# A change to a kernel

A Trainium2 kernel in raw Bass. Each change is traced through the code before it is run; then its result is given, and at the end why.

## The inputs

From the reference program:

~~~python
kernel_name = 'mk_xattn_ffn_d1_seqx_r8_200a4c'
~~~

The reference program's inputs, by name, type and shape:

~~~text
x: float32 [4, 256, 128]
ctx_1024: float32 [4, 256, 128]
L0_ffn_gate_w: float32 [128, 8]
L0_ffn_gate_b: float32 [8]
L0_ffn_w1: float32 [8, 128, 512]
L0_ffn_w3: float32 [8, 128, 512]
L0_ffn_w2: float32 [8, 512, 128]
~~~

## The kernel

This version passes the check below. Parts that the changes do not touch are left out, as marked.

~~~python
from contextlib import ExitStack
import numpy as np
import concourse.bass as bass
from concourse import mybir
P = 128
BATCH, SEQ, D = 4, 256, 128
HEADS, HEAD_DIM = 16, 8
EXPERTS, FFN, TOP_K = 8, 512, 2
EPS = 1e-5
TILES = BATCH * SEQ // P
TPB = SEQ // P
GROUPS = HEADS // 4
ROWS = 32
QK_COLS = 3 * HEAD_DIM
MAX_COL = QK_COLS + 4
# ... lines 16 to 19 left out
SCORE_COLS = SEQ + P
FT = FFN // P
TOKENS = BATCH * SEQ
SLOTS = P
SLOT_TILES = TOP_K * TOKENS // SLOTS + EXPERTS - 1
SEEN = TOKENS - SEQ
EARLY = -(-(TOP_K * SEEN - EXPERTS * (SLOTS - 1)) // SLOTS)
LATER = SLOT_TILES - EARLY
PAD_TILES = SLOT_TILES - TOP_K * TOKENS // SLOTS
PADS = EXPERTS + PAD_TILES
SLOT_ROWS = EXPERTS * TOKENS + PAD_TILES * SLOTS
WEIGHT_COL, TARGET_COL = D, D + 1
# ... lines 32 to 38 stand in the diff
        bits = np.ascontiguousarray(a, np.float32).view(np.uint32).astype(np.uint64)
        return ((bits + 0x800) & 0xFFFFF000).astype(np.uint32).view(np.float32)
    slope = np.cumprod(np.full(HEADS, 2.0 ** (-8.0 / HEADS), np.float32), dtype=np.float32)
    token = np.arange(SEQ, dtype=np.float32).reshape(TPB, P).T[:, :, None]
    q = np.zeros((P, TPB, HEADS, 8), np.float32)
    k = np.zeros((P, TPB, HEADS, 8), np.float32)
# ... lines 45 to 49 left out
    p = np.arange(P)
    fold = (p[:, None] % VHIGH == np.arange(VHIGH)) & (p[:, None] < VROWS)
    return np.concatenate([np.eye(P), np.where(p[None, :] > p[:, None], -1e30, 0.0),
                           np.where(p[:, None] > p[None, :], -1e30, 0.0),
                           q.reshape(P, -1), k.reshape(P, -1), fold], 1).astype(np.float32)
# ... lines 55 to 61 stand in the diff
    shared = np.concatenate([first_slot, full.reshape(-1), begun.reshape(-1),
                             up_to.reshape(-1), np.arange(LATER)]).astype(np.float32)
    targets = (p[:, None, None] * TILES * TOP_K + np.arange(TILES)[None, :, None] * TOP_K
               + np.arange(TOP_K)[None, None, :]).astype(np.int32).view(np.float32)
    unused = TOKENS * TOP_K + p[:, None] * PADS + np.arange(PADS)[None, :]
    unused = unused.astype(np.int32).view(np.float32)
    return np.concatenate([before, np.broadcast_to(shared, (P, shared.size)),
                           targets.reshape(P, -1), unused], 1)
def build(nc, x, ctx_in, gate_w, gate_b, w2, up_w, consts, route, out, slots, results):
# ... lines 71 to 74 left out
    with ExitStack() as stack:
        def sb(name, shape, dt=F32):
            return stack.enter_context(nc.sbuf_tensor(name, shape, dt))
        def sem(name):
            return stack.enter_context(nc.semaphore(name))
# ... lines 80 to 87 left out
        x_in = tokens[:, 0].rearrange("p (t d) -> p t d", d=D)
        x_norm = tokens[:, 1].rearrange("p (t d) -> p t d", d=D)
# ... lines 90 to 100 left out
        stats = sb("stats", [P, TILES * 2])
        veps = sb("veps", [P, TILES])
        power = sb("power", [P, TILES])
        rstd = sb("rstd", [P, TILES])
        qk_t = sb("qk_t", [P, GROUPS, 2, SEQ], F32R)
# ... lines 106 to 111 stand in the diff
        p_high = [[sb(f"p_high{i}{h}", [P, 2, SCORE_COLS], F32R) for h in range(2)]
                  for i in range(2)]
        p_low = [[sb(f"p_low{i}{h}", [P, 2, SCORE_COLS], F32R) for h in range(2)]
                 for i in range(2)]
        o_t = sb("o_t", [VROWS, GROUPS, SEQ])
        r_den = sb("r_den", [P, TPB, HALF])
        attn = sb("attn", [P, TPB, HALF, HEAD_DIM])
        x_mid = sb("x_mid", [P, TILES, D])
        pads = sb("pads", [P, PADS, ROW])
        xm = sb("xm", [P, TILES, TOP_K, ROW])
        xt = sb("xt", [P, TOKENS])
        logits = sb("logits", [P, TILES, EXPERTS])
        top = sb("top", [P, TILES, 8])
        rest = sb("rest", [P, TILES, EXPERTS])
        before_b = sb("before_b", [P, P], BF16)
        ones_b = sb("ones_b", [P, P], BF16)
        chosen = sb("chosen", [P, TILES, EXPERTS], BF16)
        best = sb("best", [P, TILES, 8])
# ... lines 130 to 137 stand in the diff
        both_places = sb("both_places", [P, TILES])
        place_i = sb("place_i", [P, TILES, TOP_K], I32)
# ... lines 140 to 159 left out
        banks = stack.enter_context(nc.psum_tensor("banks", [P, 8, 512], F32))
# ... lines 161 to 163 left out
        misc = banks[:, 7]
# ... lines 165 to 168 left out
        at = P
        first_slot = rc[:, at:at + EXPERTS]
# ... lines 171 to 175 left out
        at += LATER
        targets = rc[:, at:at + TILES * TOP_K].rearrange("p (t k) -> p t k", k=TOP_K)
        unused = rc[:, at + TILES * TOP_K:]
        def round_logits(r):
            lo, hi = ROUNDS[r]
# ... lines 181 to 187 stand in the diff
        first_s1 = ((s1, banks[:, 5:7]), (banks[:, 2:4], s1), (banks[:, 5:7], s1))
        by_sums = pv[:, SEQ:SEQ + TPB * VROWS].rearrange("p (t c) -> p t c", t=TPB)
        in_misc = misc[:, 0:TPB * VROWS].rearrange("p (t c) -> p t c", t=TPB)
        def diagonal(bank):
            return bank.rearrange("p (a b) -> p a b", b=SEQ)[:, :, 0:P]
# ... lines 193 to 202 left out
        pads_in = sem("pads_in")
# ... lines 204 to 206 left out
        y_in = [sem(f"y_in{i}") for i in range(TILES // TPB)]
        out_sem = sem("out_sem")
        dve_chain = sem("dve_chain")
# ... lines 210 to 230 left out
        x_norm_ready = sem("x_norm_ready")
        x_copied = sem("x_copied")
        x_turned = sem("x_turned")
        x_kept = sem("x_kept")
        logits_done = sem("logits_done")
        logits_kept = sem("logits_kept")
        logits_shifted = sem("logits_shifted")
        gate_exp = sem("gate_exp")
        chosen_ready = sem("chosen_ready")
        ranked = sem("ranked")
        ranks_kept = sem("ranks_kept")
        placed = sem("placed")
# ... lines 243 to 259 left out
        LAST = BATCH - 1
        @block.sync
        def _(sp):
            tiled = lambda a: a.rearrange("(n p) d -> p n d", p=P)
            sp.dma_start(x_in[:, 0:TPB], tiled(x)[:, 0:TPB]).then_inc(first_in, 16)
            sp.dma_start(k_in[:], tiled(ctx_in)[:, 0:TPB]).then_inc(k_loaded, 16)
            sp.dma_start(v_in[:], tiled(ctx_in)[:, 0:TPB]).then_inc(v_loaded, 16)
            sp.dma_start(x_in[:, TPB:], tiled(x)[:, TPB:]).then_inc(rest_in, 16)
            sp.dma_start(gate_sb[:], gate_w).then_inc(gate_in, 16)
            sp.dma_start(bias_sb[:], gate_b.partition_broadcast(P)).then_inc(gate_in, 16)
            def load_keys(b):
                sp.wait_ge(k_nat_ready, b)
                sp.dma_start(k_in[:], tiled(ctx_in)[:, ds(TPB * b, TPB)]).then_inc(k_loaded, 16)
            def load_values(b):
                sp.wait_ge(v_ready[0], b)
                sp.wait_ge(v_ready[1], b)
                sp.dma_start(v_in[:], tiled(ctx_in)[:, ds(TPB * b, TPB)]).then_inc(v_loaded, 16)
            sp.dma_start(rc[:], route).then_inc(route_in, 16)
            def fill_pads(experts):
                for e in experts:
                    sp.dma_start(slots[e * TOKENS:(e + 1) * TOKENS, :]
# ... lines 281 to 286 stand in the diff
            fill_pads(range(EXPERTS // 2))
            load_keys(2)
            fill_pads(range(EXPERTS // 2, EXPERTS))
            sp.dma_start(slots[EXPERTS * TOKENS:, :].rearrange("(n p) c -> p n c", p=P),
# ... lines 291 to 301 stand in the diff
                                          max_val=SLOT_ROWS - SLOTS)
                    sp.dma_start(xs[:, t, :], slots[ds(first, SLOTS), :]).then_inc(xs_in[t], 16)
            def load_up(t):
                if t >= UP_BUFFERS:
                    sp.wait_ge(up_done, t - UP_BUFFERS + 1)
                first = sp.value_load(tile_weights[0:1, t:t + 1], min_val=0,
                                      max_val=(EXPERTS - 1) * UP_ROWS)
                sp.dma_start(w_up[t % UP_BUFFERS][:], up_w[ds(first, UP_ROWS), :]
# ... lines 310 to 319 stand in the diff
            load_slots(range(EARLY, EARLY + 3))
            for t in range(EARLY + 1, SLOT_TILES):
                load_up(t)
# ... lines 323 to 326 left out
            sp.wait_ge(y_out, 16 * SLOT_TILES)
            for i, ts in enumerate(pieces):
                sp.dma_start(y_all[:, ts], parts[:, ts]).then_inc(y_in[i], 16)
            for i, ts in enumerate(pieces):
                sp.wait_ge(y_summed, i + 1)
                sp.dma_start(tiled(out)[:, ts], y_sum[:, ts]).then_inc(out_sem, 16)
            sp.wait_ge(out_sem, 16 * len(pieces))
        @block.tensor
        def _(pe):
            for s in (*pv_done, *pv_turned):
                pe.sem_inc(s, 1)
            def stack_group(g, bank):
                for nat, at in ((q_nat, 0), (k_nat, SEQ)):
                    for t in range(TPB):
                        src = nat[:, t * HEADS + 4 * g:t * HEADS + 4 * g + 4, :]
# ... lines 342 to 393 left out
            def turn_values(grp, to):
                for t in range(TPB):
                    for i in range(2):
                        last = nc.tensor.matmul(to[:, t, i * VHIGH:(i + 1) * VHIGH],
# ... lines 398 to 407 stand in the diff
                lo, hi = ROUNDS[r]
                for t in range(lo, hi):
                    last = nc.tensor.matmul(round_logits(r)[:, t - lo, :],
                                            xt[:, t * P:(t + 1) * P], gate_sb[:],
                                            start=True, stop=True, skip_group_check=True)
                last.then_inc(logits_done, 1)
            def rank(r):
                lo, hi = ROUNDS[r]
                ranks = round_ranks(r)
                nc.tensor.matmul(ranks[:, 0:hi - lo, :].rearrange("p t e -> p (t e)"), before_b[:],
                                 chosen[:, lo:hi].rearrange("p t e -> p (t e)"),
                                 start=True, stop=False, skip_group_check=True)
                for t in range(lo, hi):
                    last = nc.tensor.matmul(
                        ranks[:, t + 1 - lo:, :], ones_b[:],
                        chosen[:, t, :].unsqueeze(1).broadcast_to([P, hi - t, EXPERTS]),
                        start=False, stop=t == hi - 1, skip_group_check=True)
                last.then_inc(ranked, 1)
# ... lines 426 to 447 left out
            pe.wait_ge(stack_kept, GROUPS)
# ... lines 449 to 465 left out
            def sequence(b, last_one):
                for g in range(GROUPS):
                    n = 4 * b + g
                    more = [not last_one or g + ahead < GROUPS for ahead in range(4)]
                    if more[1]:
                        pe.wait_ge(q_max_ready, n + 2)
# ... lines 472 to 479 stand in the diff
                    if more[1] and not more[3]:
# ... lines 481 to 488 stand in the diff
                        scores_for_maxima((g + 3) % GROUPS, 0)
                    pe.wait_ge(pv_kept, after(n))
                    if g == 0:
                        pe.wait_ge(attn_done[1], after(b))
                    if g == 2 and not last_one:
                        pe.wait_ge(attn_done[0], after(b + 1))
                    if last_one and g == 2:
                        pe.wait_ge(q_max_ready, GROUPS * BATCH)
# ... lines 497 to 501 left out
                    if more[3] and g % 2:
                        pe.wait_ge(max_done[1], n + 3)
                        pe.wait_ge(stack_kept, n + 4)
                        scores_for_maxima((g + 3) % GROUPS, 0)
# ... lines 506 to 518 stand in the diff
                        scores_for_exp((g + 1) % GROUPS, 1)
                    pe.wait_ge(low_done[1], n + 1)
                    values(g, 1)
                    if more[3]:
                        pe.wait_ge(max_done[0], n + 4)
# ... lines 524 to 544 stand in the diff
                    pe.wait_ge(xst_done, t)
                nc.tensor.transpose(xs_ps, xs[:, t, 0:D], ident).then_inc(xs_turned, 1)
# ... lines 547 to 570 left out
            for b in range(LAST):
                sequence(b, False)
            sequence(LAST, True)
# ... lines 574 to 596 stand in the diff
                up(t)
            down(EARLY - 2)
            keep_clock(10)
# ... lines 600 to 606 stand in the diff
                    up(t)
                if t + 1 < SLOT_TILES:
                    turn_slots(t + 1)
                if t > EARLY:
                    down(t - 1)
        @block.scalar
        def _(act):
# ... lines 614 to 627 left out
            def exponentials(g, half, n):
# ... lines 629 to 632 left out
                src = s2[half][:, :, 0:SCORE_COLS]
# ... lines 634 to 645 left out
            def sequence(b, last_one):
                for g in range(GROUPS):
# ... lines 648 to 650 left out
                    elif g % 2 and not last_one:
                        exponentials(g + 1, 0, n + 1)
                        keep_sums(g, b, n)
                        keep_stack(g, misc, n + GROUPS + 1)
                        exponentials(g + 1, 1, n + 1)
                    else:
# ... lines 657 to 672 stand in the diff
                nc.scalar.activation(xt[:, lo * P:hi * P], misc[:, 0:(hi - lo) * P],
                                     ACT.Copy).then_inc(x_kept, 1)
            def copy_x(b):
# ... lines 676 to 682 stand in the diff
                nc.scalar.activation(ratio[:, lo:hi], ratio[:, lo:hi], ACT.Exp)\
                    .then_inc(gate_exp, 1)
# ... lines 685 to 694 left out
            for b in range(LAST):
                sequence(b, False)
            sequence(LAST, True)
            keep_slots(0)
# ... lines 699 to 708 stand in the diff
                silu_gate(t)
            keep_slots(EARLY)
            for t in range(EARLY, SLOT_TILES):
# ... lines 712 to 715 left out
        def _(pool):
            pool_steps = [0]
            def link(ins):
                pool_steps[0] += 1
                ins.then_inc(pool_chain, 1)
                pool.wait_ge(pool_chain, pool_steps[0])
# ... lines 722 to 724 left out
            def low_keys():
                nc.gpsimd.tensor_tensor(k_rows[:, :, 1, :].bitcast(F32R), k_src,
                                        k_rows[:, :, 0, :], ALU.subtract).then_inc(k_nat_ready, 1)
# ... lines 728 to 741 left out
            def value_columns(b, grp):
                pool.wait_ge(v_loaded, 16 * b + 16)
                for low in (False, True):
                    for t in range(TPB):
                        for i, dst in enumerate(parts(t, grp, low)):
                            at = (2 * grp + i) * 4 * HEAD_DIM
                            src = v_in[:, t, at:at + 4 * HEAD_DIM]\
# ... lines 749 to 765 left out
            def inverse_root(tiles, count):
                pool.wait_ge(var_ready, count)
                nc.gpsimd.tensor_tensor(rstd[:, tiles], veps[:, tiles], power[:, tiles], ALU.pow)\
                    .then_inc(rstd_ready, 1)
# ... lines 770 to 788 left out
            def scatter(t):
                for k in range(TOP_K):
                    nc.gpsimd.indirect_dma_start(
                        out=slots, out_offset=bass.IndirectOffsetOnAxis(place_i[:, t, k:k + 1], 0),
                        in_=xm[:, t, k, :], in_offset=None)\
                        .then_inc(slots_out[t * P // SEEN], 16)
# ... lines 795 to 826 stand in the diff
                nc.gpsimd.indirect_dma_start(
                    out=results, out_offset=bass.IndirectOffsetOnAxis(
# ... lines 829 to 831 left out
        def _(dve):
# ... lines 833 to 835 left out
            def link(ins):
                steps[0] += 1
                ins.then_inc(dve_chain, 1)
                dve.wait_ge(dve_chain, steps[0])
            var = stats[:].rearrange("p (t c) -> p t c", c=2)[:, :, 1]
            def tile_sums(src, tiles):
                for t in tiles:
                    last = nc.vector.bn_stats(bn[:, t, :], src[:, t, :])
                link(last)
            def moments(tiles, scale):
                for t in tiles:
                    last = nc.vector.bn_aggr(stats[:, 2 * t:2 * t + 2], bn[:, t, :])
                link(last)
# ... lines 849 to 855 stand in the diff
            dve.wait_ge(const_in, 16)
            nc.vector.tensor_copy(q_nat[:, :, QK_COLS:ROWS], q_const)
            nc.vector.tensor_copy(cb[:].rearrange("p a n -> p (a n)"), cf[:, 0:3 * P])\
                .then_inc(masks_ready, 1)
# ... lines 860 to 876 stand in the diff
                if half == 0 and not (isinstance(count, int) and count == 1):
                    dve.wait_ge(max_split, count - 1)
                dve.wait_ge(s1_done[half], count)
                hs = slice(2 * half, 2 * half + 2)
                nc.vector.tensor_reduce(neg_max[:, 0, hs], s1[:, :, 0:P], AX.X, ALU.max,
                                        negate=True)
                return nc.vector.tensor_reduce(neg_max[:, 1, hs], s1[:, :, P:P + SEQ], AX.X,
                                               ALU.max, negate=True).then_inc(max_done[half], 1)
            def split_maxima(count):
                if not (isinstance(count, int) and count == 1):
# ... lines 887 to 893 stand in the diff
            def place_maxima(g, count):
                dve.wait_ge(max_turned, count)
                dve.wait_ge(stack_kept, count)
                nc.vector.tensor_tensor(q_max_t[:, g, :], misc[:, 0:SEQ],
                                        qk_t[:, g, 0, :].bitcast(F32), ALU.add)\
# ... lines 899 to 933 left out
            link(x_normalised(range(7, TILES)))
# ... lines 935 to 943 stand in the diff
                dve.wait_ge(gate_in, 32)
                nc.vector.tensor_copy(before_b[:], rc[:, 0:P])
                nc.vector.memset(picks[:], 0.0)
                nc.vector.memset(best[:], NEVER)
                link(nc.vector.tensor_copy(xm[:, :, :, TARGET_COL].bitcast(I32),
# ... lines 949 to 952 left out
            def wide(r):
                lo, hi = ROUNDS[r]
                return slice(lo, hi), [P, hi - lo, EXPERTS]
            def keep_logits(r):
                ts, shape = wide(r)
                dve.wait_ge(logits_done, r + 1)
                nc.vector.tensor_tensor(logits[:, ts], round_logits(r),
                                        bias_sb[:].unsqueeze(1).broadcast_to(shape), ALU.add)\
                    .then_inc(logits_kept, 1)
            def choose(r):
                ts, shape = wide(r)
                lo, hi = ROUNDS[r]
                dve.wait_ge(logits_kept, r + 1)
# ... lines 966 to 972 stand in the diff
                for t in range(lo, hi):
# ... lines 974 to 999 stand in the diff
                                        ALU.add).then_inc(ranks_kept, 1)
                dve.wait_ge(ranks_kept, r + 1)
                nc.vector.tensor_tensor(own_place[:, ts], place[:, r, 0:hi - lo], chosen[:, ts],
                                        ALU.mult)
                link(nc.vector.tensor_tensor(at_best[:, ts], place[:, r, 0:hi - lo],
# ... lines 1005 to 1014 stand in the diff
                link(nc.vector.tensor_tensor(over[:], up_to,
                                             n_each[:].unsqueeze(1).broadcast_to(square), ALU.mult))
                link(nc.vector.tensor_reduce(n_up_to[:], over[:], AX.X, ALU.add))
                link(nc.vector.tensor_tensor(
                    passed[:, 0:count], n_up_to[:].unsqueeze(1).broadcast_to(shape),
# ... lines 1020 to 1022 left out
                nc.vector.tensor_scalar(tile_weights[:, first:first + count],
                                        tile_expert[:, 0:count], float(EXPERTS - 1), float(FFN),
                                        ALU.min, ALU.mult).then_inc(table_ready, 1)
                link(nc.vector.tensor_tensor(passed[:, 0:count], passed[:, 0:count],
                                             step[:].unsqueeze(1).broadcast_to(shape), ALU.mult))
                link(nc.vector.tensor_reduce(tile_first[:, 0:count], passed[:, 0:count], AX.X,
                                             ALU.add))
                nc.vector.scalar_tensor_tensor(tile_row[:, first:first + count],
                                               tile_first[:, 0:count], float(SLOTS),
# ... lines 1032 to 1038 stand in the diff
                link(nc.vector.tensor_reduce(n_tiles[:], over[:], AX.X, ALU.add))
                link(nc.vector.tensor_scalar(step[:], n_tiles[:], -1.0, float(EXPERTS), ALU.mult,
                                             ALU.add))
                list_tiles(n_tiles, 0, EARLY, 1)
                dve.wait_ge(rows_ready, 1)
                link(nc.vector.tensor_tensor(n_left[:], n_tiles[:], n_up_to[:], ALU.subtract))
                link(nc.vector.tensor_scalar(n_left[:], n_left[:], float(EARLY), 0.0, ALU.add,
                                             ALU.max))
                link(nc.vector.tensor_tensor(picks[:, 0:EXPERTS], n_left[:], n_tiles[:], ALU.min))
                nc.vector.tensor_scalar(first_row[:], tile_no, picks[:, 0:1], float(SLOTS),
                                        ALU.add, ALU.mult)
# ... lines 1050 to 1056 stand in the diff
                link(nc.vector.tensor_tensor(n_left[:], n_tiles[:], picks[:, 0:EXPERTS],
# ... lines 1058 to 1087 stand in the diff
                        finish_heads(b, g // 2, by_sums)
                        last = add_residual(b, g // 2)
# ... lines 1090 to 1109 stand in the diff
                if t >= 2:
                    dve.wait_ge(down_done, t - 1)
                nc.vector.tensor_tensor(hid[t % 2][:], silu[t % 2][:], u_ps[t % 2], ALU.mult)\
                    .then_inc(mul_done, 1)
            def result(t):
                dve.wait_ge(down_done, t + 1)
                nc.vector.tensor_scalar(y[:, t, :], y_ps, xs[:, t, WEIGHT_COL:WEIGHT_COL + 1],
                                        None, ALU.mult).then_inc(y_done, 1)
            for b in range(BATCH):
# ... lines 1119 to 1137 stand in the diff
                if t > EARLY:
                    result(t - 1)
            for i in range(TILES // TPB):
                ts = slice(i * TPB, (i + 1) * TPB)
# ... lines 1142 to 1168 left out
~~~

## The check

Each version is built for the chip and then run in the instruction-level simulator with its race detector on. The run must end, and the outputs must be finite and agree with the reference within bounds. A version can fail by a data race, a semaphore race, a deadlock, NaN or inf, wrong values, a read of memory that it has not written, or a refusal by the build. The simulator fills memory that was never written with NaN and refuses most reads of bytes that still belong to an earlier tile.

## Change 1, to the kernel above

~~~diff
--- before.py
+++ after.py
@@ -32,7 +32,7 @@
 ROW = D + 2
 UP_BUFFERS = 6
 UP_ROWS = D * 2 * FFN // SEQ
-ROUNDS = ((0, 4), (4, 6), (6, 8))
+ROUNDS = tuple((TPB * b, TPB * (b + 1)) for b in range(BATCH))
 NEVER = 3e38
 def constants():
     def high(a):
@@ -55,7 +55,7 @@
 def routing_constants():
     p = np.arange(P)
     before = (p[:, None] < p[None, :]).astype(np.float32)
-    first_slot = np.arange(EXPERTS) * TOKENS + 1
+    first_slot = np.arange(EXPERTS) * TOKENS
     full = first_slot[:, None] + (np.arange(EXPERTS)[None, :] + 1) * SLOTS
     begun = first_slot[:, None] + np.arange(EXPERTS)[None, :] * SLOTS
     up_to = np.arange(EXPERTS)[:, None] >= np.arange(EXPERTS)[None, :]
@@ -106,6 +106,7 @@
         q_max_t = sb("q_max_t", [P, GROUPS, SEQ], F32R)
         neg_max = sb("neg_max", [P, TPB, 4])
         max_nat = sb("max_nat", [P, TPB, 4, ROWS])
+        nothing = sb("nothing", [P, 1])
         zeros = sb("zeros", [P, TPB * D])
         v_pad = sb("v_pad", [P, TPB * HEADS * VROWS + VROWS], F32R)
         probs = [sb(f"probs{i}", [P, 2, SCORE_COLS]) for i in range(2)]
@@ -130,8 +131,9 @@
         others = sb("others", [P, TILES, EXPERTS])
         is_best = sb("is_best", [P, TILES, EXPERTS])
         ratio = sb("ratio", [P, TILES])
-        share = sb("share", [P, TILES])
-        place = sb("place", [P, len(ROUNDS), TILES + 1, EXPERTS])
+        bottom = sb("bottom", [P, TILES])
+        limits = sb("limits", [P, 3])
+        place = sb("place", [P, len(ROUNDS), TPB + 1, EXPERTS])
         own_place = sb("own_place", [P, TILES, EXPERTS])
         best_place = sb("best_place", [P, TILES])
         at_best = sb("at_best", [P, TILES, EXPERTS])
@@ -181,7 +183,7 @@
             return misc[:, SEQ:SEQ + (hi - lo) * EXPERTS].rearrange("p (t e) -> p t e", e=EXPERTS)
         def round_ranks(r):
             lo, hi = ROUNDS[r]
-            bank = banks[:, 0] if r == 1 else misc
+            bank = banks[:, 0] if r == BATCH - 2 else misc
             return bank[:, SEQ:SEQ + (hi - lo + 1) * EXPERTS]\
                 .rearrange("p (t e) -> p t e", e=EXPERTS)
         k_rows = k_nat[:, :, 0:QK_COLS].rearrange("p n (r c) -> p n r c", c=HEAD_DIM)
@@ -281,6 +283,10 @@
                                  .rearrange("(n p) c -> p n c", p=P),
                                  pads[:, e:e + 1].broadcast_to([P, TOKENS // SLOTS, ROW]))\
                         .then_inc(pads_in, 16)
+            def copy_x(b):
+                sp.wait_ge(x_norm_ready, b + 1)
+                ts = slice(TPB * b, TPB * (b + 1))
+                sp.dma_start(xm[:, ts, 1, 0:D], xm[:, ts, 0, 0:D]).then_inc(x_copied, 16)
             load_keys(1)
             load_values(1)
             sp.wait_ge(pads_ready, 1)
@@ -291,11 +297,14 @@
                          pads[:, EXPERTS:]).then_inc(pads_in, 16)
             load_values(2)
             load_keys(3)
+            copy_x(0)
             load_values(3)
             for e in range(EXPERTS):
                 sp.dma_start(w_down[:, e * FFN:(e + 1) * FFN].rearrange("p (j d) -> p j d", d=D),
                              w2.rearrange("(n p) d -> p n d", p=P)[:, e * FT:(e + 1) * FT])\
                     .then_inc(w_in, 16)
+            copy_x(1)
+            copy_x(2)
             def load_slots(tiles):
                 for t in tiles:
                     first = sp.value_load(tile_row[0:1, t:t + 1], min_val=0,
@@ -310,10 +319,12 @@
                              .rearrange("(p a) c -> p (a c)", p=P))\
                     .then_inc(up_in[t % UP_BUFFERS], 16)
             sp.wait_ge(rows_ready, 1)
-            for t in range(EARLY):
+            for t in range(2):
                 load_up(t)
             sp.wait_ge(slots_out[0], 16 * TOP_K * SEEN // P)
             load_slots(range(EARLY))
+            for t in range(2, EARLY):
+                load_up(t)
             sp.wait_ge(rows_ready, 2)
             load_up(EARLY)
             sp.wait_ge(slots_out[1], 16 * TOP_K * SEQ // P)
@@ -398,10 +409,10 @@
                                                 o_t[:, 2 * grp + i, t * P:(t + 1) * P], fold,
                                                 start=True, stop=True)
                 last.then_inc(pv_turned[grp], 1)
-            def turn_x(r):
+            def turn_x(r, at=0):
                 lo, hi = ROUNDS[r]
                 for t in range(lo, hi):
-                    last = nc.tensor.transpose(misc[:, (t - lo) * P:(t - lo + 1) * P],
+                    last = nc.tensor.transpose(misc[:, at + (t - lo) * P:at + (t - lo + 1) * P],
                                                xm[:, t, 0, 0:D], ident)
                 last.then_inc(x_turned, 1)
             def gate(r):
@@ -472,8 +483,6 @@
                         pe.wait_ge(exp_done[0], after(n + 1))
                         scores_for_exp((g + 1) % GROUPS, 0)
                     if not last_one and g == 1:
-                        if b == LAST - 1:
-                            pe.wait_ge(x_kept, 1)
                         pe.wait_ge(q_nat_ready, b + 2)
                         pe.wait_ge(k_nat_ready, b + 2)
                         stack_group(0, misc)
@@ -481,8 +490,8 @@
                         pe.wait_ge(exp_done[1], after(n + 1))
                         scores_for_exp((g + 1) % GROUPS, 1)
                     if last_one and g == 1:
-                        pe.wait_ge(x_kept, 2)
-                        gate(1)
+                        pe.wait_ge(x_kept, LAST)
+                        gate(LAST - 1)
                     if more[3] and g % 2 == 0:
                         pe.wait_ge(max_done[1], n + 3)
                         pe.wait_ge(stack_kept, n + 4)
@@ -506,13 +515,16 @@
                     if more[2]:
                         pe.wait_ge(max_split, n + 3)
                         pe.wait_ge(stack_kept, GROUPS * BATCH if last_one else n + 4)
-                        if b == LAST - 1 and g == 1:
-                            gate(0)
                         if last_one and g == 1:
-                            pe.wait_ge(logits_kept, 2)
-                        if b == LAST - 1 and g == 3:
-                            pe.wait_ge(chosen_ready, 1)
-                            rank(0)
+                            pe.wait_ge(logits_kept, LAST)
+                        if 0 < b < LAST and g == 1:
+                            pe.wait_ge(x_norm_ready, b)
+                            turn_x(b - 1, SEQ)
+                        if 0 < b < LAST and g == 2:
+                            gate(b - 1)
+                        if 0 < b < LAST and g == 3:
+                            pe.wait_ge(chosen_ready, b)
+                            rank(b - 1)
                         turn_max()
                     if more[1] and more[3]:
                         pe.wait_ge(exp_done[1], after(n + 1))
@@ -524,21 +536,23 @@
                         scores_for_maxima((g + 3) % GROUPS, 1)
                     if not last_one and g:
                         pe.wait_ge(q_max_ready, n + 3)
-                        if b == LAST - 1 and g == 1:
-                            pe.wait_ge(logits_kept, 1)
-                        if b == LAST - 1 and g == 3:
-                            pe.wait_ge(ranks_kept, 1)
+                        if b and g == 1:
+                            pe.wait_ge(x_kept, b)
+                        if b and g == 2:
+                            pe.wait_ge(logits_kept, b)
+                        if b and g == 3:
+                            pe.wait_ge(ranks_kept, b)
                         stack_group(g, misc)
                     if g % 2 and not last_one:
                         pe.wait_ge(pv_kept, after(n + 1))
                         turn_values(g // 2, by_sums)
                     if last_one and g == 1:
-                        pe.wait_ge(chosen_ready, 2)
-                        rank(1)
-                    if b >= LAST - 1 and g == 0:
+                        pe.wait_ge(chosen_ready, LAST)
+                        rank(LAST - 1)
+                    if last_one and g == 0:
                         pe.wait_ge(q_max_ready, n + 3)
-                        pe.wait_ge(x_norm_ready, b)
-                        turn_x(b - (LAST - 1))
+                        pe.wait_ge(x_norm_ready, LAST)
+                        turn_x(LAST - 1)
             def turn_slots(t):
                 pe.wait_ge(xs_in[t], 16)
                 if t:
@@ -574,23 +588,23 @@
             pe.wait_ge(pv_kept, after(GROUPS * BATCH))
             turn_values(1, in_misc)
             keep_clock(30)
-            pe.wait_ge(ranks_kept, 2)
+            pe.wait_ge(ranks_kept, LAST)
             turn_slots(0)
             pe.wait_ge(table_ready, 1)
             up(0)
             turn_slots(1)
             up(1)
             pe.wait_ge(x_norm_ready, BATCH)
-            turn_x(2)
+            turn_x(LAST)
             turn_slots(2)
             pe.wait_ge(w_in, 16 * EXPERTS)
             down(0)
-            pe.wait_ge(x_kept, 3)
-            gate(2)
+            pe.wait_ge(x_kept, BATCH)
+            gate(LAST)
             up(2)
-            pe.wait_ge(chosen_ready, 3)
-            pe.wait_ge(logits_kept, 3)
-            rank(2)
+            pe.wait_ge(chosen_ready, BATCH)
+            pe.wait_ge(logits_kept, BATCH)
+            rank(LAST)
             for t in range(3, EARLY):
                 turn_slots(t)
                 down(t - 2)
@@ -600,7 +614,7 @@
             down(EARLY - 1)
             keep_clock(20)
             pe.wait_ge(table_ready, 2)
-            pe.wait_ge(ranks_kept, 3)
+            pe.wait_ge(ranks_kept, BATCH)
             turn_slots(EARLY)
             for t in range(EARLY, SLOT_TILES + 1):
                 if t < SLOT_TILES:
@@ -657,16 +671,14 @@
                         exponentials(g + 1, 0, n + 1)
                         exponentials(g + 1, 1, n + 1)
                         keep_sums(g, b, n)
-                    if b >= LAST - 1 and g == 0:
-                        keep_x(b - (LAST - 1))
+                    if last_one and g == 0:
+                        keep_x(LAST - 1)
                     if not last_one and g % 2 == 0:
                         keep_stack(g, misc, n + GROUPS + 1)
-                    if b and g == 1:
-                        copy_x(b - 1)
-                    if b == LAST - 1 and g == 2:
-                        gate_exponentials(0)
+                    if 0 < b < LAST and g == 3:
+                        gate_exponentials(b - 1)
                     if last_one and g == 1:
-                        gate_exponentials(1)
+                        gate_exponentials(LAST - 1)
             def keep_x(r):
                 act.wait_ge(x_turned, r + 1)
                 lo, hi = ROUNDS[r]
@@ -676,7 +688,7 @@
                 act.wait_ge(x_norm_ready, b + 1)
                 ts = slice(TPB * b, TPB * (b + 1))
                 nc.scalar.activation(xm[:, ts, 1, 0:D], xm[:, ts, 0, 0:D], ACT.Copy)\
-                    .then_inc(x_copied, 1)
+                    .then_inc(x_copied, 16)
             def gate_exponentials(r):
                 lo, hi = ROUNDS[r]
                 act.wait_ge(logits_shifted, r + 1)
@@ -699,10 +711,10 @@
             silu_gate(0)
             keep_slots(1)
             silu_gate(1)
-            keep_x(2)
+            keep_x(LAST)
             copy_x(LAST)
             keep_slots(2)
-            gate_exponentials(2)
+            gate_exponentials(LAST)
             silu_gate(2)
             for t in range(3, EARLY):
                 keep_slots(t)
@@ -795,32 +807,37 @@
             def places_given(r):
                 pool.wait_ge(placed, r + 1)
                 pool.wait_ge(payload_ready, r + 1)
-                pool.wait_ge(x_copied, ROUNDS[r][1] // TPB)
+                pool.wait_ge(x_copied, 16 * (r + 1))
             def sequence(b):
                 for g in range(GROUPS):
                     n = 4 * b + g
-                    if b and g == 0:
-                        inverse_root(slice(TPB * (b - 1), TPB * b), b + 2)
                     if g == 0:
                         pool.wait_ge(stacked, n + GROUPS)
                         keys(b + 1)
                     low_probs(g + 1, n + 1)
+                    if b and g == 0:
+                        inverse_root(slice(TPB * (b - 1), TPB * b), b + 2)
                     if g % 2:
                         pool.wait_ge(pv_done[1], after(n + 1))
                         value_columns(b + 1, g // 2)
+                    if b == LAST - 1 and 0 < g:
+                        if g == 1:
+                            pool.wait_ge(pads_in, 16 * (EXPERTS + 1))
+                            places_given(0)
+                        if g < 3:
+                            scatter(g - 1)
             for b in range(LAST):
                 sequence(b)
+            places_given(1)
+            scatter(2)
             inverse_root(slice(TPB * (LAST - 1), TPB * LAST), LAST + 2)
-            pool.wait_ge(pads_in, 16 * (EXPERTS + 1))
-            places_given(0)
-            for t in range(*ROUNDS[0]):
-                scatter(t)
-            places_given(1)
-            for t in range(*ROUNDS[1]):
+            scatter(3)
+            places_given(2)
+            for t in range(*ROUNDS[2]):
                 scatter(t)
             inverse_root(slice(TPB * LAST, TILES), BATCH + 2)
-            places_given(2)
-            for t in range(*ROUNDS[2]):
+            places_given(3)
+            for t in range(*ROUNDS[3]):
                 scatter(t)
             for t in range(SLOT_TILES):
                 pool.wait_ge(y_done, t + 1)
@@ -849,7 +866,10 @@
                 at = slice(tiles[0], tiles[-1] + 1)
                 nc.vector.tensor_scalar(veps[:, at], var[:, at], EPS, scale, ALU.add, ALU.mult)\
                     .then_inc(var_ready, 1)
-            nc.vector.memset(max_nat[:], 0.0)
+            nc.vector.memset(nothing[:], 0.0)
+            nc.vector.memset(limits[:, 0:1], -NEVER / 2)
+            nc.vector.memset(limits[:, 1:2], 1.0)
+            link(nc.vector.memset(max_nat[:], 0.0))
             dve.wait_ge(first_in, 16)
             tile_sums(x_in, range(0, TPB))
             moments(range(0, TPB), float(HEAD_DIM))
@@ -860,17 +880,18 @@
             dve.wait_ge(rstd_ready, 1)
             def x_normalised(tiles):
                 for t in tiles:
-                    last = nc.vector.tensor_scalar(x_norm[:, t, :], x_in[:, t, :],
-                                                   stats[:, 2 * t:2 * t + 1], rstd[:, t:t + 1],
-                                                   ALU.subtract, ALU.mult)
+                    last = nc.vector.scalar_tensor_tensor(
+                        x_norm[:, t, :], x_in[:, t, :], stats[:, 2 * t:2 * t + 1],
+                        rstd[:, t:t + 1].broadcast_to([P, D]), ALU.subtract, ALU.mult)
                 return last
             def queries(b_next):
                 src = x_norm[:, ds(TPB * b_next, TPB), :].rearrange("p n (h c) -> p (n h) c",
                                                                     c=HEAD_DIM)
                 rows = q_nat[:, :, 0:QK_COLS].rearrange("p n (r c) -> p n r c", c=HEAD_DIM)
-                link(nc.vector.tensor_copy(
-                    rows[:, :, 0:2, :].bitcast(F32R),
-                    src.unsqueeze(2).broadcast_to([P, TPB * HEADS, 2, HEAD_DIM])))
+                twice = [P, TPB * HEADS, 2, HEAD_DIM]
+                link(nc.vector.tensor_tensor(
+                    rows[:, :, 0:2, :].bitcast(F32R), src.unsqueeze(2).broadcast_to(twice),
+                    nothing[:, 0:1].unsqueeze(2).unsqueeze(3).broadcast_to(twice), ALU.add))
                 nc.vector.tensor_tensor(rows[:, :, 2, :].bitcast(F32R), src, rows[:, :, 0, :],
                                         ALU.subtract).then_inc(q_nat_ready, 1)
             def maxima(half, count, s1=s1):
@@ -887,7 +908,9 @@
                     dve.wait_ge(max_turned, count - 1)
                 dve.wait_ge(max_done[0], count)
                 dve.wait_ge(max_done[1], count)
-                link(nc.vector.tensor_copy(max_nat[:, :, :, MAX_COL].bitcast(F32R), neg_max[:]))
+                link(nc.vector.tensor_tensor(max_nat[:, :, :, MAX_COL].bitcast(F32R), neg_max[:],
+                                             nothing[:, 0:1].unsqueeze(2)
+                                             .broadcast_to([P, TPB, 4]), ALU.add))
                 nc.vector.tensor_tensor(max_nat[:, :, :, MAX_COL + 1].bitcast(F32R), neg_max[:],
                                         max_nat[:, :, :, MAX_COL], ALU.subtract)\
                     .then_inc(max_split, 1)
@@ -935,9 +958,9 @@
             def x_mid_normalised(b):
                 dve.wait_ge(rstd_ready, b + 3)
                 for t in range(TPB * b, TPB * (b + 1)):
-                    last = nc.vector.tensor_scalar(xm[:, t, 0, 0:D], x_mid[:, t, :],
-                                                   stats[:, 2 * t:2 * t + 1], rstd[:, t:t + 1],
-                                                   ALU.subtract, ALU.mult)
+                    last = nc.vector.scalar_tensor_tensor(
+                        xm[:, t, 0, 0:D], x_mid[:, t, :], stats[:, 2 * t:2 * t + 1],
+                        rstd[:, t:t + 1].broadcast_to([P, D]), ALU.subtract, ALU.mult)
                 last.then_inc(x_norm_ready, 1)
             def routing_constants_in():
                 dve.wait_ge(route_in, 16)
@@ -966,7 +989,8 @@
                 for t in range(lo, hi):
                     last = nc.vector.max(top[:, t, :], logits[:, t, :])
                 link(last)
-                nc.vector.tensor_copy(best[:, ts, 0], top[:, ts, 0])
+                nc.vector.tensor_tensor(best[:, ts, 0], top[:, ts, 0],
+                                        nothing[:].broadcast_to([P, hi - lo]), ALU.add)
                 nc.vector.tensor_tensor(ratio[:, ts], top[:, ts, 1], top[:, ts, 0], ALU.subtract)\
                     .then_inc(logits_shifted, 1)
                 link(nc.vector.memset(top[:, ts, TOP_K:], NEVER))
@@ -974,26 +998,27 @@
                     last = nc.vector.match_replace(rest[:, t, :], top[:, t, :], logits[:, t, :],
                                                    -NEVER)
                 link(last)
-                nc.vector.tensor_scalar(chosen[:, ts], rest[:, ts], -NEVER / 2, None, ALU.is_lt)\
+                limit = limits[:, 0:1].unsqueeze(2).broadcast_to(shape)
+                nc.vector.tensor_tensor(chosen[:, ts], rest[:, ts], limit, ALU.is_lt)\
                     .then_inc(chosen_ready, 1)
                 for t in range(lo, hi):
                     last = nc.vector.match_replace(others[:, t, :], best[:, t, :], logits[:, t, :],
                                                    -NEVER)
                 link(last)
-                link(nc.vector.tensor_scalar(is_best[:, ts], others[:, ts], -NEVER / 2, None,
-                                             ALU.is_lt))
+                link(nc.vector.tensor_tensor(is_best[:, ts], others[:, ts], limit, ALU.is_lt))
             def weigh(r):
                 ts, shape = wide(r)
                 dve.wait_ge(gate_exp, r + 1)
-                link(nc.vector.tensor_scalar(share[:, ts], ratio[:, ts], 1.0, None, ALU.add))
-                link(nc.vector.reciprocal(share[:, ts], share[:, ts]))
-                nc.vector.tensor_copy(xm[:, ts, 0, WEIGHT_COL], share[:, ts])
-                nc.vector.tensor_tensor(xm[:, ts, 1, WEIGHT_COL], share[:, ts], ratio[:, ts],
+                share = xm[:, ts, 0, WEIGHT_COL]
+                link(nc.vector.tensor_tensor(bottom[:, ts], ratio[:, ts],
+                                             limits[:, 1:2].broadcast_to([P, TPB]), ALU.add))
+                link(nc.vector.reciprocal(share, bottom[:, ts]))
+                nc.vector.tensor_tensor(xm[:, ts, 1, WEIGHT_COL], share, ratio[:, ts],
                                         ALU.mult).then_inc(payload_ready, 1)
             def give_places(r):
                 ts, shape = wide(r)
                 lo, hi = ROUNDS[r]
-                before = first_slot if r == 0 else place[:, r - 1, ROUNDS[r - 1][1] - ROUNDS[r - 1][0]]
+                before = first_slot if r == 0 else place[:, r - 1, TPB]
                 dve.wait_ge(ranked, r + 1)
                 nc.vector.tensor_tensor(place[:, r, 0:hi - lo + 1], round_ranks(r),
                                         before.unsqueeze(1).broadcast_to([P, hi - lo + 1, EXPERTS]),
@@ -1005,10 +1030,10 @@
                                              is_best[:, ts], ALU.mult))
                 nc.vector.tensor_reduce(both_places[:, ts], own_place[:, ts], AX.X, ALU.add)
                 link(nc.vector.tensor_reduce(best_place[:, ts], at_best[:, ts], AX.X, ALU.add))
-                nc.vector.tensor_scalar(place_i[:, ts, 0], best_place[:, ts], -1.0, None, ALU.add)
-                nc.vector.scalar_tensor_tensor(place_i[:, ts, 1], both_places[:, ts], -1.0,
-                                               best_place[:, ts], ALU.add, ALU.subtract)\
-                    .then_inc(placed, 1)
+                nc.vector.tensor_tensor(place_i[:, ts, 0], best_place[:, ts],
+                                        nothing[:].broadcast_to([P, hi - lo]), ALU.add)
+                nc.vector.tensor_tensor(place_i[:, ts, 1], both_places[:, ts], best_place[:, ts],
+                                        ALU.subtract).then_inc(placed, 1)
             square = [P, EXPERTS, EXPERTS]
             def list_tiles(n_each, first, count, signal):
                 shape = [P, count, EXPERTS]
@@ -1032,7 +1057,7 @@
                                                first_row[:, 0:count], ALU.mult, ALU.add)\
                     .then_inc(rows_ready, 1)
             def early_tiles():
-                seen = place[:, 1, ROUNDS[1][1] - ROUNDS[1][0]]
+                seen = place[:, LAST - 1, TPB]
                 nc.vector.tensor_scalar(first_row[:], tile_no, float(SLOTS), None, ALU.mult)
                 link(nc.vector.tensor_tensor(over[:], seen.unsqueeze(2).broadcast_to(square), full,
                                              ALU.is_ge))
@@ -1050,7 +1075,7 @@
                 link(nc.vector.scalar_tensor_tensor(steps_on[:], picks[:, 1:], float(EXPERTS),
                                                     picks[:, 0:EXPERTS], ALU.add, ALU.subtract))
             def later_tiles():
-                seen = place[:, 2, ROUNDS[2][1] - ROUNDS[2][0]]
+                seen = place[:, LAST, TPB]
                 link(nc.vector.tensor_tensor(over[:], seen.unsqueeze(2).broadcast_to(square), begun,
                                              ALU.is_gt))
                 link(nc.vector.tensor_reduce(n_tiles[:], over[:], AX.X, ALU.add))
@@ -1058,30 +1083,48 @@
                                              ALU.subtract))
                 link(nc.vector.tensor_tensor(step[:], steps_on[:], n_left[:], ALU.subtract))
                 list_tiles(n_left, EARLY, LATER, 2)
+            def keep_x(r):
+                lo, hi = ROUNDS[r]
+                dve.wait_ge(x_turned, r + 1)
+                nc.vector.tensor_copy(xt[:, lo * P:hi * P], misc[:, SEQ:2 * SEQ])\
+                    .then_inc(x_kept, 1)
+            def mid_sums(b):
+                tile_sums(x_mid, range(TPB * b, TPB * (b + 1)))
+                moments(range(TPB * b, TPB * (b + 1)), 1.0)
             def sequence(b, last_one):
                 for g in range(GROUPS):
                     n = 4 * b + g
+                    routes = 0 < b < LAST
                     more = [not last_one or g + ahead < GROUPS for ahead in range(4)]
                     if not last_one and g == 0:
                         dve.wait_ge(stacked, 4 * b + GROUPS)
                     low_probs(g, n)
                     if last_one and g == 1:
-                        keep_logits(1)
+                        keep_logits(LAST - 1)
+                        choose(LAST - 1)
+                    if routes and g == 1:
+                        x_mid_normalised(b - 1)
                     if more[3]:
                         maxima(0, n + 4)
                     if more[2]:
                         place_maxima((g + 2) % GROUPS, n + 3)
-                    if b and g == 0:
-                        x_mid_normalised(b - 1)
-                    if b == LAST - 1 and g == 1:
-                        keep_logits(0)
-                    if b == LAST - 1 and g == 3:
-                        give_places(0)
+                    if routes and g == 1:
+                        keep_x(b - 1)
+                    if routes and g == 2:
+                        keep_logits(b - 1)
+                    if routes and g == 3:
+                        give_places(b - 1)
+                    if last_one and g == 0:
+                        x_mid_normalised(LAST - 1)
                     if not last_one and g == 0:
                         queries(b + 1)
                     if more[3]:
                         maxima(1, n + 4)
                         split_maxima(n + 4)
+                    if routes and g == 0:
+                        mid_sums(b - 1)
+                    if routes and g == 2:
+                        choose(b - 1)
                     if last_one and g < GROUPS - 1:
                         low_probs(g + 1, n + 1, 0)
                     if not last_one and g % 2:
@@ -1090,20 +1133,18 @@
                     if last_one and g >= 2:
                         finish_heads(b, g - 2, in_misc)
                         last = add_residual(b, g - 2)
+                    if g == GROUPS - 1:
+                        link(last)
                     if b == 0 and g == 0:
                         routing_constants_in()
-                    if b >= LAST - 1 and g == 1:
-                        choose(b - (LAST - 1))
-                    if b == LAST - 1 and g == 2:
-                        weigh(0)
+                    if routes and g == 3:
+                        weigh(b - 1)
                     if last_one and g == 1:
-                        give_places(1)
-                        weigh(1)
-                    if last_one and g == 2:
+                        give_places(LAST - 1)
+                        weigh(LAST - 1)
                         early_tiles()
-                link(last)
-                tile_sums(x_mid, range(TPB * b, TPB * (b + 1)))
-                moments(range(TPB * b, TPB * (b + 1)), 1.0)
+                if b >= LAST - 1:
+                    mid_sums(b)
             def multiply(t):
                 dve.wait_ge(up_done, t + 1)
                 dve.wait_ge(silu_done, t + 1)
@@ -1119,19 +1160,19 @@
                 sequence(b, b == LAST)
             x_mid_normalised(LAST)
             multiply(0)
-            keep_logits(2)
-            choose(2)
+            keep_logits(LAST)
+            choose(LAST)
             multiply(1)
-            give_places(2)
-            weigh(2)
+            give_places(LAST)
+            weigh(LAST)
+            result(0)
             multiply(2)
-            result(0)
+            result(1)
+            later_tiles()
             for t in range(3, EARLY):
                 multiply(t)
-                result(t - 2)
-            later_tiles()
-            for t in range(EARLY - 2, EARLY):
-                result(t)
+                result(t - 1)
+            result(EARLY - 1)
             for t in range(EARLY, SLOT_TILES + 1):
                 if t < SLOT_TILES:
                     multiply(t)
~~~

### Trace

1. Hunks in order.
- `ROUNDS` becomes four rounds of two tiles. `first_slot` drops its +1. `nothing`, `bottom` and `limits` are added, `share` is removed, and `place` becomes [4, 3, 8].
- `round_ranks` uses bank 0 for r == 2.
- SP gains `copy_x(0..2)` as DMAs with +16 on `x_copied`. `load_up(2..4)` moves behind `load_slots`.
- PE: for b = 1, 2, `turn_x`, `gate` and `rank` run at g = 1, 2, 3 in `misc[SEQ:]`. Round 2 runs in the last sequence and round 3 after it.
- ACT: round 2 and 3 `keep_x`, all `gate_exponentials`, and `copy_x(LAST)` with +16.
- Pool: `places_given` waits on `16 * (r + 1)`, and scatters are interleaved.
- DVE: scalar forms become tensor forms, `keep_x` and `mid_sums` are new, and the tail is reordered.

2. Constants. TPB = 2, TILES = 8, SEEN = 768, EARLY = ceil((1536 - 1016)/128) = 5, SLOT_TILES = 23. `slots_out[0]` expects 16*12 = 192, which is tiles 0 to 5 twice, hence rounds 0, 1 and 2. This agrees with `scatter(t)` and its index `t * P // SEEN`.

3. Does dropping the +1 shift rows? `place` starts at e*1024 plus rank. `own_place` and `at_best` multiply by 0/1 masks, and `place_i` now subtracts nothing. `full` and `begun` derive from the same `first_slot`, so comparisons with `seen` keep their meaning. The rows are equal to the former ones.

4. New operands. `nothing` is [P,1]; unsqueezed twice it is [P,1,1,1] and broadcasts to [P,32,2,8], three free dims. `limits[:, 0:1].unsqueeze(2)` gives [P,1,1], broadcast to [P,2,8]. Both buffers are written before `link(nc.vector.memset(max_nat[:], 0.0))`, whose completion on DVE follows those memsets. `limits[:, 2]` is never read. `bottom` is written and linked before `reciprocal`, and `share` now names `xm[:, ts, 0, WEIGHT_COL]`, linked before the product reads it.

5. `misc` at b = 1. At g = 1 PE has waited on `stack_kept` n+4, writes `misc[256:512]` by `turn_x(0, SEQ)`, then `turn_max` writes `misc[0:256]`. DVE waits `max_turned`, then `x_turned`, and PE's `stack_group(1, misc)` waits on `q_max_ready` and `x_kept` 1. At g = 2 `gate(0)` comes before `turn_max`, and `logits_kept` 1 guards the next stack. At g = 3 `rank(0)` is guarded by `ranks_kept` 1. b = 2 repeats this with counts of 2. The printed writers and readers of the bank take turns.

6. Normalisation counts. DVE calls `mid_sums(0)` at b=1 g=0, `mid_sums(1)` at b=2 g=0, and `mid_sums(2)` and `(3)` at sequence ends. Pool's `inverse_root` at b=1 waits `var_ready` 3, and DVE at g=1 waits `rstd_ready` 3. Pool has already issued `low_probs(4, 4)`, at b=0 g=3, before that wait, so PE can supply DVE's g=0 maxima. No cycle is visible.

7. Could Pool's new waits close a cycle? At b=2 g=1 it waits for `placed` 1 and `payload_ready` 1 (DVE b=1 g=3) and `x_copied` 16. SP's `copy_x(0)` follows `load_keys(3)`, which needs `k_nat_ready` 3 from Pool at b=1. After `sequence(2)`, `places_given(1)` needs counts of 2 from DVE b=2 g=3; then `inverse_root` releases DVE's `x_mid_normalised(2)` in the last sequence. `places_given(2)` needs DVE's last g=1, which is after that release. Progress holds.

8. DVE tail. PE runs `down(0)`, `up(2)`, then at t=3 `down(1)`, `up(3)`, and at t=4 `down(2)`, `up(4)`. DVE order is result 0, multiply 2, result 1, later_tiles, multiply 3, result 2, multiply 4, result 3, result 4. Each `down_done` and `up_done` needed is produced by a call not waiting for a later DVE step. SP's delayed `load_up(2)` follows only slots that PE also needs. This order terminates.

9. Who can meet `x_copied`? SP issues `copy_x(0)` after `x_norm_ready` 1, and `copy_x(1)` after `x_norm_ready` 2. SP does not wait on the first DMA's completion. Pool then waits `x_copied` >= 16 for round 0. Is DMA 1's issue behind that wait? `x_norm_ready` 2 comes from DVE at b=2 g=1, which needs `rstd_ready` 4, issued by Pool at b=2 g=0, before Pool's wait at g=1. No edge from the wait, nor from DMA 0's completion, reaches DMA 1's issue. The w_down loads between them carry no wait either.

10. Does one SP queue order them? The Trainium skill's DMA page says completion is not FIFO per issuing engine, and that two in-flight DMAs sharing a semaphore let early engine completions of the second fill the first's count. On `x_copied` alone the 16 could therefore be a mix, and `scatter(0)` could then read `xm[:, 0, 1, 0:D]` before it lands. The same holds for the wait of 32 against DMA 2: SP's copy 2 needs `x_norm_ready` 3, whose chain passes `inverse_root(2)`, behind Pool's `places_given(1)`. That one is ordered after the 32 wait, so this second suspicion closes.

11. ACT's +16 from `copy_x(LAST)`: ACT first runs `keep_x(LAST)`, needing PE's `turn_x(LAST)` after `turn_slots(0)`, which needs `xs_in[0]`, `slots_out[0]` 192 and thus Pool's wait of 48. It too is ordered. Only the first wait is left without such an ordering of the later DMA behind it. Printed partial-wait DMA semaphores elsewhere are either per transfer (`xs_in[t]`, `y_in[i]`) or gated by consumption (`k_nat_ready`, `up_done`).

12. Weighing. Values, bank use and progress hold on the printed lines. The suspect spot is `pool.wait_ge(x_copied, 16 * (r + 1))` at r = 0, behind which DMA 1's issue is not ordered. In typical timing DMA 0 lands long before, so only an ordering check would see a fault there. The forecast is a semaphore race, with real doubt over whether the detector treats transfers of one queue as ordered.

Verdict before the run: it fails with a semaphore race (chance of passing: 46 in 100).

### Result

The version passed the check. It also gave the right result on a Trainium2 chip.

## Why change 1 passed

A near version failed with a data race:

~~~text
RaceCondition: Single-core race (core 0)
READ(bottom) without proper synchronization with prior op WRITE(bottom) which is DVE instruction #167, but this READ is only synchronized with DVE instructions through #166.
Prior Instruction I-4142 : DVE TensorTensor wait:S[gate_exp]>=1 out=[dt.float32@bottom_set:[[8, 128], [1, 2]]] in=[dt.float32@ratio_set:[[8, 128], [1, 2]], dt.float32@limits_set+1:[[3, 128], [0, 2]]] op=AluOpType.add  update:S[dve_chain]++1
Current Instruction I-4144 : DVE Reciprocal wait:S[dve_chain]>=37 out=[dt.float32@xm_set+128:[[2080, 128], [260, 2]]] in=[dt.float32@bottom_set:[[8, 128], [1, 2]]]  update:S[dve_chain]++1
~~~

From that version to this one:

~~~diff
--- before.py
+++ after.py
@@ -1134,4 +1134,6 @@
                         finish_heads(b, g - 2, in_misc)
                         last = add_residual(b, g - 2)
+                    if g == GROUPS - 1:
+                        link(last)
                     if b == 0 and g == 0:
                         routing_constants_in()
@@ -1142,5 +1144,4 @@
                         weigh(LAST - 1)
                         early_tiles()
-                link(last)
                 if b >= LAST - 1:
                     mid_sums(b)
~~~

The easiest place to break is `dve_chain`. `link` raises `steps[0]`, attaches an increment to the instruction passed in, and waits at the current point for that total. This is sound only if no other `link` call falls between issuing that instruction and linking it.

At `b` = 1, `g` = 3 the change puts `weigh(b - 1)`, with two links, after `last = add_residual(b, g // 2)`. The new `if g == GROUPS - 1:` `link(last)` stands before it, so the residual's increment is already counted.

In the near version `link(last)` stood after the loop. The residual still carried the increment, earlier in the queue than its count. The wait for 37 was therefore met one instruction early. The message shows this: the `Reciprocal` I-4144 waits for 37 but is ordered only through #166, while I-4142, which writes `bottom`, is #167.

The deciding rule comes from the code of `link`. The need for the wait is on the skill's VectorE page: DRAIN does not make a same-engine read-after-write safe. The passing kernel kept the late `link(last)` safely because no linking call printed there follows the final `add_residual` of a sequence; `weigh(0)` ran at `g` = 2.

The trace in hindsight. No step visited the moved `link(last)`, and step 1 does not list it. Step 4 closed `bottom` with "written and linked before `reciprocal`", assuming that each wait value matches its own increment. Reading `link` beside the new `weigh(b - 1)` would have shown that this depends on where `link(last)` stands.

Steps 9 and 10 led to the forecast of a semaphore race through two copies sharing `x_copied`. The printed lines show no edge from the completion of `copy_x(0)` to the issue of `copy_x(1)`, and the skill's DMA page does warn of such mixed counts. Step 12 turned that into a predicted report while doubting how the detector treats one queue. The detector raised nothing, and the chip result was right. The chip result alone does not prove that the sharing is ordered. This version passes with this sharing in it.

To carry over. When a helper attaches a counted increment to an instruction saved earlier, check that no other call of the helper was inserted between that instruction's issue and its link. Otherwise the waits in between can be met one instruction early.
